# A change to a kernel

A Trainium2 kernel in Tile for eight cores. Each change is traced through the code before it is run; then its result is given, and at the end why.

## The inputs

From the reference program:

~~~python
kernel_name = 'mk_macaron_d1_jaxref_r8_32f7de'
~~~

The reference program's inputs, by name, type and shape, before any split over the cores:

~~~text
L0_attn_x: bfloat16 [8, 512, 128]
L0_attn_q_w: bfloat16 [128, 128]
L0_attn_q_b: bfloat16 [128]
L0_attn_kv_w: bfloat16 [128, 256]
L0_attn_kv_b: bfloat16 [256]
L0_attn_o_w: bfloat16 [128, 128]
L0_attn_o_b: bfloat16 [128]
L0_ffn_ln_gamma: bfloat16 [128]
L0_ffn_ln_beta: bfloat16 [128]
L0_ffn_abel_w: bfloat16 [128, 128]
L0_ffn_abel_b: bfloat16 [128]
L0_ffn_moe_gate_w: bfloat16 [128, 8]
L0_ffn_moe_gate_b: bfloat16 [8]
L0_ffn_ew1: bfloat16 [8, 128, 256]
L0_ffn_eb1: bfloat16 [8, 256]
L0_ffn_ew2: bfloat16 [8, 256, 128]
L0_ffn_eb2: bfloat16 [8, 128]
L0_ffn_gens: bfloat16 [3, 128, 128]
L0_ffn_gc_w: bfloat16 [256, 1]
L0_ffn_gc_b: bfloat16 [1]
~~~

## The kernel

This version passes the check below.

~~~python
import math
import ml_dtypes
import numpy as np
from concourse import bass, mybir
F32 = mybir.dt.float32
BF = mybir.dt.bfloat16
HF = mybir.dt.float16
AF = mybir.ActivationFunctionType
ALU = mybir.AluOpType
AX = mybir.AxisListType
P = 128
T = 512
NT = 4
NH = 16
HD = 8
E = 8
EPS = 1e-5
SQ = 2
LAT = 0.13
_S177 = math.sqrt(177.0)
X3 = 2.0 / 3.0
X1 = X3 * (1 + _S177) / 88
X2 = X3 * (1 + _S177) / 352
X4 = (-271 + 29 * _S177) / (315 * X3)
X5 = 11 * (-1 + _S177) / (1260 * X3)
X6 = 11 * (-9 + _S177) / (5040 * X3)
X7 = (89 - _S177) / (5040 * X3 * X3)
Y2 = (857 - 58 * _S177) / 630
def input_shard_spec():
    return {"L0_attn_x": (("core_a", "core_b", "hbm"), None, None)}
class K:
    pass
def _consts():
    k = np.arange(P)
    ca = np.zeros((P, 2 * P), np.float16)
    ca[:, 0:P] = np.eye(P)
    ca[:, P:] = k[:, None] <= k[None, :]
    t = np.arange(T)
    cb = np.zeros((19, 3, 512), np.float32)
    cb[0:3, 0] = np.stack([np.ones(T), (t // 16) * 16, t % 16])
    for i in range(16):
        cb[3 + i, 0] = (t % 256) // 16 == i
    slope = np.arange(1, NH + 1) / NH
    cq = cb[:, 1].reshape(19, NH, 32)
    ck = cb[:, 2].reshape(19, NH, 32)
    cq[0, :, 10] = slope
    cq[0, :, 11] = slope
    cq[1, :, 8] = -1
    cq[2, :, 9] = -1
    ck[0, :, 8] = slope
    ck[0, :, 9] = slope
    ck[1, :, 10] = 1
    ck[2, :, 11] = 1
    for i in range(16):
        cq[3 + i, :, 12 + i] = 1
        ck[3 + i, :, 12:12 + i] = -30000.0
    return ca, cb.reshape(19, 1536).astype(np.float16)
def kernel(tc, ins, outs):
    with tc.sbuf_pool(name="w", bufs=1) as wp, tc.sbuf_pool(name="act", bufs=1) as ap, \
         tc.sbuf_pool(name="rot", bufs=2) as rp, tc.psum_pool(name="ps", bufs=1) as pp:
        _Kernel(tc, ins, outs, wp, ap, rp, pp).build()
class _Kernel:
    def __init__(self, tc, ins, outs, wp, ap, rp, pp):
        self.tc, self.nc, self.out = tc, tc.nc, outs[0]
        self.I = {k[3:]: v for k, v in ins.items()}
        self.wp, self.ap, self.rp, self.pp = wp, ap, rp, pp
        self.ev, self.parked, self.now, self.sn, self.pf = {}, {}, 0.0, 0, 0.55e-3
    def m(self, shape, dt, name):
        return self.pp.tile(shape, dt, name=name, tag="m", bufs=4)
    def s(self, shape, dt, name):
        return self.pp.tile(shape, dt, name=name, tag="s", bufs=2)
    def fire(self, name):
        self.ev[name] = self.now
        for st in self.parked.pop(name, []):
            st[0] = max(st[0], self.now)
            self.live.append(st)
    def spawn(self, g, bias=0.0):
        self.feed([self.now, bias + self.bias, self.count, g, None])
        self.count += 1
    def feed(self, st):
        while True:
            keep = self.now, self.bias
            self.now, self.bias = st[0], st[1]
            v = next(st[3], None)
            self.now, self.bias = keep
            if v is None:
                return
            if isinstance(v, str):
                if v not in self.ev:
                    self.parked.setdefault(v, []).append(st)
                    st[4] = None
                    return
                st[0] = max(st[0], self.ev[v])
            elif isinstance(v, tuple):
                st[4] = v
                self.live.append(st)
                return
            else:
                st[0] += v
    def run(self, stages):
        self.live, self.count, self.bias, free = [], 0, 0.0, {}
        for t, bias, g in stages:
            self.now = t
            self.spawn(g, bias)
        while self.live:
            go = lambda st: max(st[0], free.get(st[4][0], 0.0)) if st[4] else st[0]
            st = min(self.live, key=lambda st: (go(st) + st[1], st[2]))
            self.live.remove(st)
            if st[4]:
                eng, dur = st[4]
                free[eng] = go(st) + dur
                st[0] = free[eng] + LAT
            self.feed(st)
        assert not self.parked, list(self.parked)
    def pe(self, cols):
        return ("P", cols * self.pf)
    def sslot(self):
        self.sn += 1
        if self.sn > 2:
            yield "s%d" % (self.sn - 2)
    def gelu(self, **kw):
        self.nc.scalar.activation(func=AF.Gelu, **kw)
    def exp(self, **kw):
        self.nc.scalar.activation(func=AF.Exp, **kw)
    def loads(self):
        nc, I, wp = self.nc, self.I, self.wp
        row = lambda a: a.rearrange("(o p) -> o p", o=1)
        ca_np, cb_np = _consts()
        wt = lambda shape, name, dt=BF: wp.tile(shape, dt, name=name)
        self.x = x = self.ap.tile([P, 2, 2, P], BF, name="x")
        xr = I["attn_x"][0].rearrange("(h p t) c -> p h t c", h=2, t=2)
        ca = wt([P, 2 * P], "ca", HF)
        self.ew1, self.ew2 = ew1, ew2 = wt([P, E, 2 * P], "ew1"), wt([P, E, 2, P], "ew2")
        self.brow = brow = wt([1, 3 * P + 32], "brow")
        gw, gens = wt([P, E], "gw"), wt([P, 3, P], "gens")
        self.gcab, self.gcb = gcab, gcb = wt([P, P], "gcab"), wt([P, 1], "gcb")
        self.eb2, self.abw = eb2, abw = wt([E, P], "eb2"), wt([P, P], "abw")
        rows, erow = wt([4, P], "rows"), wt([E, P, 2], "erow")
        self.warm = warm = wp.tile([P, 1], F32, name="warm")
        nc.vector.memset(warm[:], 0.0)
        nc.scalar.activation(out=warm[:], in_=warm[:], func=AF.Gelu)
        self.dum = wt([P, P], "dum")
        nc.vector.memset(self.dum[:], 0.0)
        self.ones = ones = wp.tile([1, P], BF, name="ones")
        nc.vector.memset(ones[:], 1.0)
        self.mhalf = wp.tile([P, NT], F32, name="mhalf")
        nc.vector.memset(self.mhalf[:], -0.5)
        idx = nc.vector.partition_id() % 3
        w1 = lambda a, b: nc.sync.dma_start(out=ew1[:, a:b], in_=I["ffn_ew1"][a:b].rearrange("e p h -> p e h"))
        w2 = lambda a, b: nc.sync.dma_start(out=ew2[:, a:b], in_=I["ffn_ew2"][a:b].rearrange("e (p c) d -> p e c d", c=2))
        nc.sync.dma_start(out=x[:, 0], in_=xr[:, 0])
        nc.sync.dma_start(out=ca[:], in_=nc.inline_tensor(ca_np, "ca_c")[:, :])
        nc.sync.dma_start(out=gens[:], in_=I["ffn_gens"].rearrange("n p c -> p n c"))
        nc.sync.dma_start(out=x[:, 1], in_=xr[:, 1])
        nc.gpsimd.dma_start(out=rows[0:1, :], in_=row(I["ffn_ln_gamma"]))
        nc.gpsimd.dma_start(out=rows[1:2, :], in_=row(I["ffn_ln_beta"]))
        nc.gpsimd.dma_start(out=rows[2:4, :], in_=I["ffn_gc_w"].rearrange("(c p) o -> (c o) p", p=P))
        self.gbb = gbb = wt([P, E], "gbb")
        nc.gpsimd.dma_start(out=gbb[:], in_=row(I["ffn_moe_gate_b"]).broadcast_to([P, E]))
        nc.sync.dma_start(out=erow[:], in_=I["ffn_eb1"].rearrange("e (p c) -> e p c", c=2))
        w1(0, 2)
        nc.sync.dma_start(out=gw[:], in_=I["ffn_moe_gate_w"][:, :])
        w2(0, 2)
        w1(2, 4)
        nc.sync.dma_start(out=eb2[:], in_=I["ffn_eb2"][:, :])
        w2(2, 4)
        w1(4, 8)
        w2(4, 8)
        sd = nc.sync.dma_start
        sd(out=abw[:], in_=I["ffn_abel_w"][:, :])
        sd(out=brow[:, 0:P], in_=row(I["ffn_abel_b"]))
        sd(out=gcab[:], in_=I["ffn_gc_w"][0:P].rearrange("p o -> o p").broadcast_to([P, P]))
        sd(out=gcb[:], in_=row(I["ffn_gc_b"]).broadcast_to([P, 1]))
        self.qw, self.kvw, self.ow = qw, kvw, ow = wt([P, P], "qw"), wt([P, 2 * P], "kvw"), wt([P, P], "ow")
        self.cb, self.qbr = cb, qbr = wt([19, 3, 512], "cb", HF), wt([1, 2, P], "qbr")
        sd(out=qw[:], in_=I["attn_q_w"][:, :])
        sd(out=kvw[:], in_=I["attn_kv_w"][:, :])
        sd(out=cb[:].rearrange("p a b -> p (a b)"), in_=nc.inline_tensor(cb_np, "cb_c")[:, :])
        sd(out=qbr[:, 0, :], in_=row(I["attn_q_b"]))
        sd(out=qbr[:, 1, :], in_=row(I["attn_kv_b"][0:P]))
        sd(out=brow[:, P + 32:2 * P + 32], in_=row(I["attn_kv_b"][P:2 * P]))
        sd(out=ow[:], in_=I["attn_o_w"][:, :])
        sd(out=brow[:, 2 * P + 32:3 * P + 32], in_=row(I["attn_o_b"]))
        self.identb = ca[:, 0:P]
        self.idx, self.gens = idx, gens
        self.ident = wp.tile([P, P], F32, name="ident")
        nc.scalar.copy(out=self.ident[:], in_=self.identb)
        self.cols = wp.tile([P, 20], F32, name="cols")
        self.gw32 = wp.tile([P, E], F32, name="gw32")
        self.tri = wp.tile([P, P], BF, name="tri")
        self.erow, self.rows, self.gw, self.ca = erow, rows, gw, ca
        self.Rb = wp.tile([P, P + 1], HF, name="Rb")
    def cols_stage(self):
        nc = self.nc
        yield self.pe(200)
        ct = self.m([P, 20], F32, "ct")
        for c in range(2):
            nc.tensor.matmul(ct[:, 8 * c:8 * c + 8], lhsT=self.erow[:, :, c], rhs=self.identb[0:E, 0:E], start=True, stop=True)
        nc.tensor.matmul(ct[:, 16:20], lhsT=self.rows[:], rhs=self.identb[0:4, 0:4], start=True, stop=True)
        yield "A", 0.17
        nc.scalar.copy(out=self.cols[:], in_=ct[:])
        nc.scalar.copy(out=self.gw32[:], in_=self.gw[:])
        self.fire("cols")
    def attn_consts(self):
        nc, wp = self.nc, self.wp
        yield "G", 0.23
        nc.gpsimd.tensor_copy(out=self.tri[:], in_=self.ca[:, P:2 * P])
        sc = 1.0 / math.sqrt(HD)
        self.qwp = wp.tile([P, NH, 32], HF, name="qwp")
        self.kwp = wp.tile([P, NH, 32], HF, name="kwp")
        self.vaug = self.ap.tile([P, NT, NH, 16], HF, name="vaug")
        yield "G", 0.455
        nc.gpsimd.memset(self.qwp[:], 0.0)
        yield "G", 0.455
        nc.gpsimd.memset(self.kwp[:], 0.0)
        yield "G", 0.88
        nc.gpsimd.memset(self.vaug[:], 1.0)
        yield 3.0
        hd = lambda a: a.rearrange("p (h d) -> p h d", d=HD)
        self.crhs = self.cb[:, 0, :]
        self.cq = self.cb[:, 1, :].rearrange("p (h d) -> p h d", d=32)
        self.ck = self.cb[:, 2, :].rearrange("p (h d) -> p h d", d=32)
        yield "G", 0.257
        nc.gpsimd.tensor_scalar(out=self.qwp[:, :, 0:HD], in0=hd(self.qw[:]), scalar1=sc, scalar2=0.0, op0=ALU.mult, op1=ALU.add)
        yield "G", 0.23
        nc.gpsimd.tensor_copy(out=self.kwp[:, :, 0:HD], in_=hd(self.kvw[:, 0:P]))
        yield "G", 0.49
        nc.gpsimd.tensor_scalar(out=self.cq[0:1, :, 0:HD], in0=hd(self.qbr[:, 0, :]), scalar1=sc, scalar2=0.0, op0=ALU.mult, op1=ALU.add)
        nc.gpsimd.tensor_copy(out=self.ck[0:1, :, 0:HD], in_=hd(self.qbr[:, 1, :]))
        self.fire("consts")
    def attn_rows(self):
        nc = self.nc
        self.cqk = self.ap.tile([P, 4, 2, T], HF, name="cqk")
        yield "consts"
        yield "eF"
        def evac(g, i, ps):
            yield "A", 0.478
            nc.scalar.copy(out=self.cqk[:, g, i, :], in_=ps[:])
            self.fire("cqk%d_%d" % (g, i))
        for g in range(4):
            for i, c_ in enumerate((self.cq, self.ck)):
                if g > 0:
                    yield "cqk%d_%d" % (g - 1, i)
                yield self.pe(T)
                ps = self.m([P, T], F32, "cps")
                nc.tensor.matmul(ps[:], lhsT=c_[:, 4 * g:4 * g + 4, :].rearrange("p a b -> p (a b)"), rhs=self.crhs, start=True, stop=True)
                self.spawn(evac(g, i, ps), 0.2)
    def expm(self):
        nc, wp, tc = self.nc, self.wp, self.tc
        t2 = lambda n: wp.tile([P, 2, P], F32, name=n)
        stt = nc.vector.scalar_tensor_tensor
        g, rA, tA, l0 = t2("g32"), t2("ex_rA"), t2("ex_tA"), t2("ex_l0")
        u, a2, l, r, t0 = t2("ex_u"), t2("ex_a2"), t2("ex_l"), t2("ex_r"), t2("ex_t")
        yield "V", 0.135
        nc.vector.tensor_scalar(out=g[:, 0, :], in0=self.gens[:, bass.ds(self.idx, 1), :].rearrange("p o c -> p (o c)"),
                                scalar1=2.0 ** -SQ, scalar2=None, op0=ALU.mult)
        yield "P", 0.21
        tp = self.m([P, P], F32, "ext")
        nc.tensor.transpose(tp[:], g[:, 0, :], self.ident[:])
        yield "A", 0.16
        nc.scalar.copy(out=g[:, 1, :], in_=tp[:])
        self.fire("ex_g")
        def prod(l, r):
            ps = self.m([P, 2, P], F32, "exps")
            nc.tensor.matmul(ps[:, 0, :], lhsT=l[:, 1, :], rhs=r[:, 0, :], start=True, stop=True)
            nc.tensor.matmul(ps[:, 1, :], lhsT=r[:, 0, :], rhs=l[:, 1, :], start=True, stop=True)
            return ps
        def low():
            yield "G", 0.257
            i4 = wp.tile([P, P], F32, name="ex_i4")
            nc.gpsimd.tensor_scalar(out=i4[:], in0=self.ident[:], scalar1=X4, scalar2=0.0, op0=ALU.mult, op1=ALU.add)
            yield "G", 0.363
            nc.gpsimd.tensor_scalar(out=rA[:], in0=g[:], scalar1=X5, scalar2=0.0, op0=ALU.mult, op1=ALU.add)
            yield "G", 0.82
            for k in range(2):
                nc.gpsimd.tensor_tensor(out=rA[:, k, :], in0=rA[:, k, :], in1=i4[:], op=ALU.add)
            self.fire("ex_rA0")
            yield "G", 0.82
            for k in range(2):
                nc.gpsimd.tensor_tensor(out=tA[:, k, :], in0=g[:, k, :], in1=self.ident[:], op=ALU.add)
            yield "ex_a2"
            yield "V", 0.335
            stt(out=tA[:], in0=a2[:], scalar=Y2, in1=tA[:], op0=ALU.mult, op1=ALU.add)
            self.fire("ex_tA")
        def square(a2p):
            yield "A", 0.264
            nc.scalar.copy(out=a2[:], in_=a2p[:])
            self.fire("ex_a2")
            yield "G", 0.363
            nc.gpsimd.tensor_scalar(out=l0[:], in0=a2[:], scalar1=X3, scalar2=0.0, op0=ALU.mult, op1=ALU.add)
            yield "ex_rA0"
            yield "V", 0.335
            stt(out=rA[:], in0=a2[:], scalar=X6, in1=rA[:], op0=ALU.mult, op1=ALU.add)
            self.fire("ex_rA")
        self.spawn(low())
        yield "P", 0.6
        a2p = prod(g, g)
        self.spawn(square(a2p))
        yield "V", 0.335
        stt(out=u[:], in0=a2p[:], scalar=X2 / X1, in1=g[:], op0=ALU.mult, op1=ALU.add)
        yield "ex_a2"
        yield "P", 0.53
        a4p = prod(a2, u)
        yield "ex_rA"
        yield "V", 0.67
        stt(out=l[:], in0=a4p[:], scalar=X1, in1=l0[:], op0=ALU.mult, op1=ALU.add)
        stt(out=r[:], in0=a4p[:], scalar=X7 * X1, in1=rA[:], op0=ALU.mult, op1=ALU.add)
        yield "P", 0.53
        a8p = prod(l, r)
        yield "ex_tA"
        yield "V", 0.335
        nc.vector.tensor_tensor(out=t0[:], in0=a8p[:], in1=tA[:], op=ALU.add)
        cur = t0
        for s_ in range(SQ - 1):
            yield "P", 0.53
            ps = prod(cur, cur)
            yield "V", 0.331
            cur = t2("ex_s%d" % s_)
            nc.vector.tensor_copy(out=cur[:], in_=ps[:])
        yield "P", 0.53
        ps = prod(cur, cur)
        yield "V", 0.2
        send = wp.tile([P, P], F32, name="ex_send")
        nc.vector.tensor_copy(out=send[:], in_=ps[:, bass.ds((2 - self.idx) // 2, 1), :].rearrange("p o c -> p (o c)"))
        yield "G", 0.1
        allE = wp.tile([P, 8, P], F32, name="allE")
        with tc.collective(replica_groups=[list(range(8))], shared_outs=[allE[:]], sems=1) as cc:
            (recv,) = cc.sems
            cc.remote_dma_broadcast_einops(allE[:], send[:], remote_sem=recv, repeat="R p f -> S p R f")
            cc.wait_inc(recv, 16, acquire=[allE[:]])
        yield 4.6
        yield "P", 0.27
        vps = self.m([P, P], F32, "vps")
        nc.tensor.matmul(vps[:], lhsT=allE[:, 1, :], rhs=allE[:, 0, :], start=True, stop=True)
        yield "V", 0.2
        v = wp.tile([P, P], F32, name="ex_v")
        nc.vector.tensor_copy(out=v[:], in_=vps[:])
        yield "P", 0.53
        rps = self.m([P, 2, P], F32, "rps")
        nc.tensor.matmul(rps[:, 1, :], lhsT=allE[:, 2, :], rhs=v[:], start=True, stop=True)
        nc.tensor.matmul(rps[:, 0, :], lhsT=v[:], rhs=allE[:, 2, :], start=True, stop=True)
        yield "V", 0.2
        rT = wp.tile([P, P], F32, name="rT")
        nc.vector.tensor_copy(out=rT[:], in_=rps[:, 1, :])
        yield "P", 0.14
        rg = self.m([P, 1], F32, "rg")
        nc.tensor.matmul(rg[:], lhsT=rT[:], rhs=self.cols[:, 19:20], start=True, stop=True)
        yield "A", 0.16
        nc.scalar.copy(out=self.Rb[:, 0:P], in_=rps[:, 0, :])
        yield "V", 0.07
        nc.vector.tensor_copy(out=self.Rb[:, P:P + 1], in_=rg[:])
        self.fire("R")
    def stats(self, xin):
        nc = self.nc
        mv = self.rp.tile([P, 2, 2], F32, name="mv", bufs=4)
        st = self.rp.tile([P, 2, 6], F32, name="st", bufs=3)
        for t in range(2):
            nc.vector.bn_stats(out=st[:, t, :], in_=xin[:, t, :])
        for t in range(2):
            nc.vector.bn_aggr(out=mv[:, t, :], in_=st[:, t, :])
        return mv
    def rsqrt_affine(self, mv, a, b, name):
        nc = self.nc
        v = self.rp.tile([P, 2], F32, name="v_" + name)
        r = self.rp.tile([P, 2], F32, name="r_" + name)
        nc.vector.tensor_scalar(out=v[:], in0=mv[:, :, 1], scalar1=a, scalar2=b, op0=ALU.mult, op1=ALU.add)
        yield "G", 0.68
        nc.gpsimd.tensor_tensor(out=r[:], in0=v[:], in1=self.mhalf[:, 0:2], op=ALU.pow)
        return r
    def ffn_tiles(self, nt, n):
        ap = self.ap
        F = K()
        F.nt, F.n = nt, n
        F.xnT = ap.tile([P, nt, P], HF, name="xnT" + n)
        F.xnf = ap.tile([P, nt, P], F32, name="xnf" + n)
        F.w = ap.tile([P, nt, E], F32, name="wgt" + n)
        F.wb = ap.tile([P, nt, E], HF, name="wb" + n)
        F.base = ap.tile([P, nt, P], F32, name="base" + n)
        F.ab = ap.tile([P, nt, P], HF, name="ab" + n)
        F.agl = ap.tile([P, nt], F32, name="agl" + n)
        F.ms = ap.tile([P, nt, P], HF, name="ms" + n)
        return F
    def ffn_norm(self, F, xin, t0, ev):
        nc, rp = self.nc, self.rp
        n = F.n + str(t0)
        yield "V", 0.85
        mv = self.stats(xin)
        rr = yield from self.rsqrt_affine(mv, 1.0 + EPS, EPS * EPS, "rr")
        yield "V", 0.512
        z = rp.tile([P, 2, P], F32, name="zf")
        for t in range(2):
            nc.vector.tensor_scalar(out=z[:, t, :], in0=xin[:, t, :], scalar1=mv[:, t, 0:1], scalar2=rr[:, t:t + 1],
                                    op0=ALU.subtract, op1=ALU.mult)
        self.spawn(self.ffn_base(F, xin, t0, mv), 0.25)
        yield self.pe(700)
        zt = self.m([P, 2, P], F32, "zt")
        for t in range(2):
            nc.tensor.transpose(zt[:, t, :], z[:, t, :], self.ident[:])
        yield "cols"
        g, b = self.cols[:, 16:17], self.cols[:, 17:18]
        xnT, xnf = F.xnT[:, t0:t0 + 2], F.xnf[:, t0:t0 + 2]
        def half():
            if F.nt == 4:
                yield "A", 0.451
                nc.scalar.activation(out=xnT, in_=zt[:], func=AF.Identity, scale=g, bias=b)
            else:
                yield "V", 0.452
                nc.vector.tensor_scalar(out=xnT, in0=zt[:], scalar1=g, scalar2=b, op0=ALU.mult, op1=ALU.add)
            self.fire("xnT" + n)
        self.spawn(half())
        yield "V", 0.452
        nc.vector.tensor_scalar(out=xnf, in0=zt[:], scalar1=g, scalar2=b, op0=ALU.mult, op1=ALU.add)
        self.fire("xnf" + n)
    def ffn_base(self, F, xin, t0, mv):
        nc, rp = self.nc, self.rp
        yield "V", 0.07
        r = yield from self.rsqrt_affine(mv, 1.0, EPS, "r")
        ca = rp.tile([P, 2], F32, name="ca_")
        cb = rp.tile([P, 2], F32, name="cb_")
        yield "G", 0.65
        nc.gpsimd.tensor_scalar(out=ca[:], in0=r[:], scalar1=0.5, scalar2=1.0, op0=ALU.mult, op1=ALU.add)
        nc.gpsimd.tensor_tensor(out=cb[:], in0=r[:], in1=mv[:, :, 0], op=ALU.mult)
        nc.gpsimd.tensor_scalar(out=cb[:], in0=cb[:], scalar1=-0.5, scalar2=0.0, op0=ALU.mult, op1=ALU.add)
        for t in range(2):
            yield "G", 0.42
            nc.gpsimd.tensor_scalar(out=F.base[:, t0 + t, :], in0=xin[:, t, :], scalar1=ca[:, t:t + 1], scalar2=cb[:, t:t + 1],
                                    op0=ALU.mult, op1=ALU.add)
        self.fire("base%s%d" % (F.n, t0))
    def ffn_gate(self, F):
        nc, rp, nt = self.nc, self.rp, F.nt
        lg = None
        for h in range(nt // 2):
            yield "xnf%s%d" % (F.n, 2 * h)
            for t in range(2 * h, 2 * h + 2):
                yield self.pe(300 if nt == 4 else 500)
                if lg is None:
                    lg = self.m([P, nt, E], F32, "lg")
                nc.tensor.matmul(lg[:, t, :], lhsT=F.xnf[:, t, :], rhs=self.gw32[:], start=True, stop=True)
        yield "V", 0.1 + 0.077 * nt + 0.3
        l = rp.tile([P, nt, E], F32, name="l%d" % nt)
        nc.vector.tensor_tensor(out=l[:], in0=lg[:], in1=self.gbb[:].unsqueeze(1).to_broadcast([P, nt, E]), op=ALU.add)
        m8 = rp.tile([P, nt, 8], F32, name="m8%d" % nt)
        for t in range(nt):
            nc.vector.max(out=m8[:, t, :], in_=l[:, t, :])
        th = rp.tile([P, nt], F32, name="th%d" % nt)
        w2 = rp.tile([P, nt], F32, name="w2%d" % nt)
        nc.vector.tensor_tensor(out=th[:], in0=m8[:, :, 0], in1=m8[:, :, 1], op=ALU.subtract)
        yield "A", 0.1
        nc.scalar.activation(out=th[:], in_=th[:], func=AF.Tanh, scale=0.5)
        yield "V", 0.85
        w = F.w
        wa = rp.tile([P, nt, E], F32, name="wa%d" % nt)
        bc = lambda a: a.to_broadcast([P, nt, E])
        tt = nc.vector.tensor_tensor
        tt(out=wa[:], in0=l[:], in1=bc(m8[:, :, 0:1]), op=ALU.is_ge)
        tt(out=w[:], in0=l[:], in1=bc(m8[:, :, 1:2]), op=ALU.is_ge)
        nc.vector.tensor_scalar(out=w2[:], in0=th[:], scalar1=-0.5, scalar2=0.5, op0=ALU.mult, op1=ALU.add)
        tt(out=wa[:], in0=wa[:], in1=bc(th[:].unsqueeze(2)), op=ALU.mult)
        tt(out=w[:], in0=w[:], in1=bc(w2[:].unsqueeze(2)), op=ALU.mult)
        tt(out=w[:], in0=w[:], in1=wa[:], op=ALU.add)
        nc.vector.tensor_copy(out=F.wb[:], in_=w[:])
        self.fire("w" + F.n)
        if nt == 2:
            yield "start" + F.n
        yield self.pe(128 * nt)
        wt = self.m([E, nt, P], HF, "wt")
        for t in range(nt):
            nc.tensor.transpose(wt[:, t, :], F.wb[:, t, :], self.identb)
        yield "V", 0.08 + 0.063 * nt
        wT = rp.tile([E, nt, P], HF, name="wT%d" % nt)
        nc.vector.tensor_copy(out=wT[:], in_=wt[:])
        yield self.pe(128 * nt)
        F.mt = self.m([P, nt, P], F32, "mt")
        nc.tensor.matmul(F.mt[:].rearrange("p t c -> p (t c)"), lhsT=self.eb2[:], rhs=wT[:].rearrange("p t c -> p (t c)"),
                         start=True, stop=False)
        self.fire("mt" + F.n)
    def ffn_experts(self, F, after):
        nc, rp, nt, n = self.nc, self.rp, F.nt, F.n
        K_ = 4 // nt
        U = E // K_
        W = nt * P
        for h in range(nt // 2):
            yield "xnT%s%d" % (n, 2 * h)
        if after:
            yield after
        xn = F.xnT[:].rearrange("p t c -> p (t c)")
        F.p, F.folds = {}, 0
        for u in list(range(3)) + ["abel"] + list(range(3, U)):
            yield from self.sslot()
            s_ev = "s%d" % self.sn
            if u == "abel":
                yield self.pe(2 * W)
                abp = self.s([P, nt, P], F32, "abp")
                self.bias_rows(abp, 0, nt)
                for t in range(nt):
                    nc.tensor.matmul(abp[:, t, :], lhsT=F.xnT[:, t, :], rhs=self.abw[:], start=False, stop=t == nt - 1)
                self.spawn(self.ffn_abel(F, abp, s_ev))
                continue
            yield self.pe(2 * K_ * W)
            hp = self.s([P, K_, 2, W], F32, "hp")
            for k in range(K_):
                e = K_ * u + k
                for c in range(2):
                    nc.tensor.matmul(hp[:, k, c, :], lhsT=self.ew1[:, e, :].rearrange("p (j c) -> p c j", c=2)[:, c, :], rhs=xn,
                                     start=True, stop=True)
            self.spawn(self.ffn_unit(F, u, hp, s_ev))
            if u == 0:
                self.fire("start" + n)
        self.fire("e" + n)
    def ffn_unit(self, F, u, hp, s_ev):
        nc, rp, nt, n = self.nc, self.rp, F.nt, F.n
        K_ = 4 // nt
        U = E // K_
        yield "A", 2 * K_ * (0.145 + 0.107 * nt)
        h = rp.tile([P, K_, 2, nt * P], HF, name="h", bufs=6)
        for k in range(K_):
            e = K_ * u + k
            for c in range(2):
                self.gelu(out=h[:, k, c, :], in_=hp[:, k, c, :], bias=self.cols[:, 8 * c + e:8 * c + e + 1])
        self.fire(s_ev)
        if n == "F" and u == U - 1:
            yield "A", 1.4
            self.exp(out=self.warm[:], in_=self.warm[:])
        yield self.pe(1024)
        eo = self.m([P, K_, nt, P], F32, "eo")
        for k in range(K_):
            for t in range(nt):
                for c in range(2):
                    nc.tensor.matmul(eo[:, k, t, :], lhsT=h[:, k, c, t * P:(t + 1) * P], rhs=self.ew2[:, K_ * u + k, c, :],
                                     start=(c == 0), stop=(c == 1))
        yield "w" + n
        yield "V", 0.602
        p = rp.tile([P, K_, nt, P], HF, name="p", bufs=8)
        wv = F.w[:, :, K_ * u:K_ * u + K_].rearrange("p t e -> p e t").unsqueeze(3).to_broadcast([P, K_, nt, P])
        nc.vector.tensor_tensor(out=p[:], in0=eo[:], in1=wv, op=ALU.mult)
        F.p[u] = p
        self.fire("p%s%d" % (n, u))
        if u < U - 2:
            if u % 2 == 0:
                return
            yield "p%s%d" % (n, u - 1)
            yield "G", 1.105
            acc = rp.tile([P, K_, nt, P], HF, name="acc")
            nc.gpsimd.tensor_tensor(out=acc[:], in0=F.p[u - 1][:], in1=p[:], op=ALU.add)
            p = acc
        yield "mt" + n
        yield self.pe(512)
        F.folds += 1
        last = F.folds == (U - 2) // 2 + 2
        for k in range(K_):
            for t in range(nt):
                nc.tensor.matmul(F.mt[:, t, :], lhsT=p[:, k, t, :], rhs=self.identb, start=False,
                                 stop=(last and k == K_ - 1 and t == nt - 1))
        if last:
            for h in range(nt // 2):
                yield "A", 0.27
                nc.scalar.copy(out=F.ms[:, 2 * h:2 * h + 2], in_=F.mt[:, 2 * h:2 * h + 2])
                self.fire("ms%s%d" % (n, 2 * h))
    def ffn_abel(self, F, abp, s_ev):
        nc, rp, nt = self.nc, self.rp, F.nt
        yield "A", 0.05 + 0.107 * nt
        self.gelu(out=F.ab[:], in_=abp[:])
        self.fire(s_ev)
        yield "G", 0.1 + 0.26 * nt
        tmp = rp.tile([P, nt, P], F32, name="tmp%d" % nt, bufs=1)
        nc.gpsimd.tensor_tensor(out=tmp[:], in0=F.ab[:], in1=self.gcab[:].unsqueeze(1).to_broadcast([P, nt, P]), op=ALU.mult)
        yield "V", 0.25 + 0.134 * nt
        nc.vector.tensor_reduce(out=F.agl[:], in_=tmp[:], axis=AX.X, op=ALU.add)
        nc.vector.tensor_scalar(out=F.agl[:], in0=F.agl[:], scalar1=self.gcb[:], scalar2=0.5, op0=ALU.add, op1=ALU.mult)
        self.fire("agl" + F.n)
    def ffn_tail(self, F, t0, xout, done):
        nc, rp = self.nc, self.rp
        yield "R"
        yield "ms%s%d" % (F.n, t0)
        yield self.pe(258)
        mo = self.m([P, 2, P + 1], F32, "mo")
        for t in range(2):
            nc.tensor.matmul(mo[:, t, :], lhsT=F.ms[:, t0 + t, :], rhs=self.Rb[:], start=True, stop=True)
        gl = rp.tile([P, 2], F32, name="gl")
        gm = rp.tile([P, 2], F32, name="gm")
        ga = rp.tile([P, 2], F32, name="ga")
        yield "agl" + F.n
        yield "base%s%d" % (F.n, t0)
        yield "A", 0.29
        for t in range(2):
            nc.scalar.activation(out=gl[:, t:t + 1], in_=mo[:, t, P:P + 1], func=AF.Tanh, scale=0.5, bias=F.agl[:, t0 + t:t0 + t + 1])
        yield "V", 0.73
        nc.vector.tensor_scalar(out=ga[:], in0=gl[:], scalar1=-0.25, scalar2=0.25, op0=ALU.mult, op1=ALU.add)
        nc.vector.tensor_scalar(out=gm[:], in0=gl[:], scalar1=0.25, scalar2=0.25, op0=ALU.mult, op1=ALU.add)
        for t in range(2):
            base = F.base[:, t0 + t, :]
            nc.vector.scalar_tensor_tensor(out=base, in0=F.ab[:, t0 + t, :], scalar=ga[:, t:t + 1], in1=base,
                                           op0=ALU.mult, op1=ALU.add)
        yield "V", 0.53
        for t in range(2):
            nc.vector.scalar_tensor_tensor(out=xout[:, t, :], in0=mo[:, t, 0:P], scalar=gm[:, t:t + 1], in1=F.base[:, t0 + t, :],
                                           op0=ALU.mult, op1=ALU.add)
        self.fire(done)
    def attn_pre(self, xin, hf, ev):
        nc, rp, ap = self.nc, self.rp, self.ap
        yield ev
        yield "V", 0.85
        mv = self.stats(xin)
        r = yield from self.rsqrt_affine(mv, 1.0, EPS, "ra")
        yield "V", 0.512
        z = rp.tile([P, 2, P], HF, name="za")
        for t in range(2):
            nc.vector.tensor_scalar(out=z[:, t, :], in0=xin[:, t, :], scalar1=mv[:, t, 0:1], scalar2=r[:, t:t + 1],
                                    op0=ALU.subtract, op1=ALU.mult)
        yield "P", 0.3
        zt = self.m([P, 2, P], HF, "zta")
        for t in range(2):
            nc.tensor.transpose(zt[:, t, :], z[:, t, :], self.identb)
        yield "V", 0.331
        xT = rp.tile([P, 2 * P], HF, name="xT")
        nc.vector.tensor_copy(out=xT[:].rearrange("c (p t) -> c t p", t=2), in_=zt[:])
        xT_time = self.now
        self.pf = 0.84e-3
        def evac(g, qk):
            yield "cqk%d_0" % g
            yield "cqk%d_1" % g
            yield "V", 0.602
            qkt = ap.tile([P, 2, 256], HF, name="qkt%d_%d" % (g, hf))
            nc.vector.tensor_tensor(out=qkt[:], in0=qk[:], in1=self.cqk[:, g, :, hf * 256:hf * 256 + 256], op=ALU.add)
            self.qk[hf].append(qkt)
            self.fire("qk%d_%d" % (g, hf))
        def values(vp):
            out, in_ = self.vaug[:, 2 * hf:2 * hf + 2, :, 0:HD], vp[:].rearrange("p t (h d) -> p t h d", d=HD)
            if hf == 0:
                yield "A", 0.264
                nc.scalar.copy(out=out, in_=in_)
            else:
                yield "V", 0.331
                nc.vector.tensor_copy(out=out, in_=in_)
            self.fire("v%d" % hf)
        for g in range(4):
            if g > 1:
                yield "qk%d_%d" % (g - 2, hf)
            yield self.pe(512)
            qk = self.m([P, 2, 256], F32, "qk")
            for i, w_ in enumerate((self.qwp, self.kwp)):
                nc.tensor.matmul(qk[:, i, :], lhsT=w_[:, 4 * g:4 * g + 4, :].rearrange("p a b -> p (a b)"), rhs=xT[:], start=True, stop=True)
            self.spawn(evac(g, qk))
            if g == 0:
                yield self.pe(700)
                vp = self.m([P, 2, P], F32, "vp")
                self.bias_rows(vp, P + 32, 2)
                for t in range(2):
                    nc.tensor.matmul(vp[:, t, :], lhsT=xT[:, t * P:(t + 1) * P], rhs=self.kvw[:, P:2 * P], start=False, stop=t == 1)
                self.spawn(values(vp))
    def attn_core(self):
        nc, rp = self.nc, self.rp
        chunks = [(hf, hp, kh) for hf in range(2) for hp in range(NH // 2) for kh in range(hf + 1)]
        loc, done = {}, [0, 0]
        def pv(hf, hp):
            for jj in range(2):
                h = 2 * hp + jj
                for qi in range(2):
                    last = 2 * hf + qi
                    for i in range(last + 1):
                        tl, off = loc[hf, hp, i]
                        o = off + qi * P
                        nc.tensor.matmul(self.yp[hf][:, h, qi, 0:9], lhsT=tl[:, jj, o:o + P], rhs=self.vaug[:, i, h, 0:9],
                                         start=(i == 0), stop=(i == last))
        def chunk(n, sp, s_ev):
            hf, hp, kh = chunks[n]
            diag = kh == hf
            w = 384 if diag else 512
            yield "A", 0.691 if diag else 0.904
            pt = rp.tile([P, 2, T], BF, name="pt", bufs=10)
            self.exp(out=pt[:, :, 0:w], in_=sp[:, :, 0:w])
            self.fire(s_ev)
            for kk in range(2):
                loc[hf, hp, 2 * kh + kk] = (pt, 256 * kk - (P * kk if diag else 0))
            if n == len(chunks) - 1:
                self.pf = 0.55e-3
                self.fire("c1")
            if not diag:
                return
            d = pt[:].rearrange("p j (k q) -> p j k q", k=2)[:, :, :, 0:P]
            pool = hf == 0 and hp % 2 == 0
            yield ("G", 1.107) if pool else ("V", 0.335)
            (nc.gpsimd if pool else nc.vector).tensor_tensor(
                out=d, in0=d, in1=self.tri[:].unsqueeze(1).unsqueeze(1).to_broadcast([P, 2, 2, P]), op=ALU.mult)
            yield "v%d" % hf
            yield "P", 0.25 if hf == 0 else 0.47
            if done[hf] == 0:
                self.yp[hf] = self.m([P, NH, 2, 16], F32, "yp")
            done[hf] += 1
            pv(hf, hp)
            if done[hf] == NH // 2:
                self.fire("y%d" % hf)
        for n, (hf, hp, kh) in enumerate(chunks):
            g, j0 = hp // 2, 2 * (hp % 2)
            diag = kh == hf
            K_ = 28 if diag else 12
            yield "qk%d_%d" % (g, hf)
            yield from self.sslot()
            s_ev = "s%d" % self.sn
            yield "P", 0.43 if diag else 0.53
            sp = self.s([P, 2, T], F32, "sp")
            for kk in range(2):
                q0 = P * kk if diag else 0
                for jj in range(2):
                    r = 32 * (j0 + jj)
                    nc.tensor.matmul(sp[:, jj, 256 * kk:256 * kk + 256 - q0], lhsT=self.qk[kh][g][r:r + K_, 1, kk * P:(kk + 1) * P],
                                     rhs=self.qk[hf][g][r:r + K_, 0, q0:256], start=True, stop=True)
            self.spawn(chunk(n, sp, s_ev))
    def attn_post(self, hf, xin, xout, done):
        nc, rp = self.nc, self.rp
        yield "y%d" % hf
        yp = self.yp[hf]
        yield "V", 0.8
        rs = rp.tile([P, NH, 2], F32, name="rs")
        nc.vector.reciprocal(out=rs[:], in_=yp[:, :, :, 8])
        yn = rp.tile([P, 2, NH, HD], HF, name="yn")
        for t in range(2):
            nc.vector.tensor_tensor(out=yn[:, t], in0=yp[:, :, t, 0:HD], in1=rs[:, :, t:t + 1].to_broadcast([P, NH, HD]), op=ALU.mult)
        yield "P", 0.25
        yt = self.m([P, 2, P], HF, "yt")
        for t in range(2):
            nc.tensor.transpose(yt[:, t, :], yn[:, t].rearrange("p h d -> p (h d)"), self.identb)
        yield "V", 0.2
        yT = rp.tile([P, 2 * P], HF, name="yT")
        nc.vector.tensor_copy(out=yT[:], in_=yt[:].rearrange("p t c -> p (t c)"))
        yield "P", 0.53
        op_ = self.m([P, 2, P], F32, "op_")
        self.bias_rows(op_, 2 * P + 32, 2)
        yv = yT[:].rearrange("c (p t) -> c t p", t=2)
        for t in range(2):
            nc.tensor.matmul(op_[:, t, :], lhsT=yv[:, t, :], rhs=self.ow[:], start=False, stop=t == 1)
        yield "V", 0.335
        nc.vector.tensor_tensor(out=xout, in0=op_[:], in1=xin, op=ALU.add)
        self.fire(done)
    def gather(self, xo, hf, ev):
        nc, tc = self.nc, self.tc
        yield ev
        yield "G", 0.1
        every = self.ap.tile([P, 8, 2 * P], BF, name="every%d" % hf)
        with tc.collective(replica_groups=[list(range(8))], shared_outs=[every[:]], sems=1) as cc:
            (recv,) = cc.sems
            cc.remote_dma_broadcast_einops(every[:], xo[:].rearrange("p t c -> p (t c)"), remote_sem=recv, repeat="R p f -> S p R f")
            cc.wait_inc(recv, 16, acquire=[every[:]])
        o = self.out[:, hf * 256:hf * 256 + 256, :].rearrange("r (p t) c -> p r (t c)", t=2)
        for q in range(2):
            nc.sync.dma_start(out=o[:, 4 * q:4 * q + 4], in_=every[:, 4 * q:4 * q + 4])
    def build(self):
        with self.tc.manual_schedule():
            self.plan()
    def bias_rows(self, ps, o, nt):
        self.nc.tensor.matmul(ps[:], lhsT=self.ones[:], rhs=self.brow[:, o:o + P].unsqueeze(1).to_broadcast([1, nt, P]),
                              start=True, stop=False)
    def dummy(self, since, until):
        if since:
            yield since
        d = self.m([P, P], F32, "dump")
        while until not in self.ev:
            yield "P", 0.43 if self.now < 5.2 else 0.24
            for _ in range(4):
                self.nc.tensor.matmul(d[:], lhsT=self.dum[:], rhs=self.dum[:], start=True, stop=True)
    def plan(self):
        ap = self.ap
        self.qk, self.yp = [[], []], {}
        self.loads()
        x0 = self.x
        x1 = [ap.tile([P, 2, P], F32, name="x1_%d" % h) for h in range(2)]
        x2 = [ap.tile([P, 2, P], F32, name="x2_%d" % h) for h in range(2)]
        xo = [ap.tile([P, 2, P], BF, name="xo_%d" % h) for h in range(2)]
        F, GA, GB = self.ffn_tiles(4, "F"), self.ffn_tiles(2, "A"), self.ffn_tiles(2, "B")
        G = (GA, GB)
        def second(h):
            yield "x2_%d" % h
            yield from self.ffn_norm(G[h], x2[h], 0, None)
        st = [(2.4 + 1.4 * h, 0.0, self.ffn_norm(F, x0[:, h], 2 * h, None)) for h in range(2)]
        st += [(3.4, 0.0, self.expm()), (4.9, 0.0, self.cols_stage()), (0.0, 0.0, self.ffn_experts(F, None)), (0.0, 0.0, self.ffn_gate(F)),
               (7.0, 0.5, self.attn_consts()), (0.0, 0.3, self.attn_rows())]
        for h in range(2):
            st += [(0.0, 0.4 * h, self.ffn_tail(F, 2 * h, x1[h], "x1_%d" % h)),
                   (0.0, 0.0 * h, self.attn_pre(x1[h], h, "x1_%d" % h))]
        st += [(0.0, 0.0, self.attn_core())]
        for h in range(2):
            st += [(0.0, 0.0 * h, self.attn_post(h, x1[h][:], x2[h][:], "x2_%d" % h)),
                   (0.0, 0.0 * h, second(h)),
                   (0.0, 0.0 * h, self.ffn_gate(G[h])),
                   (0.0, 0.0, self.ffn_experts(G[h], "c1" if h == 0 else "eA")),
                   (0.0, 0.0, self.ffn_tail(G[h], 0, xo[h], "xo%d" % h)),
                   (0.0, 0.0, self.gather(xo[h], h, "xo%d" % h))]
        st += [(0.4, 0.1, self.dummy(None, "startF"))]
        self.run(st)
~~~

## The check

Each version is built for the chip and then run in the instruction-level simulator with its race detector on. The run must end, and the outputs must be finite and agree with the reference within bounds. A version can fail by a data race, a semaphore race, a deadlock, NaN or inf, wrong values, a read of memory that it has not written, or a refusal by the build. The simulator fills memory that was never written with NaN and refuses most reads of bytes that still belong to an earlier tile. Tile gives a tile its slot at its first write; tiles of one tag take their slots in the order in which the code first writes them, while other ready work may be reordered; a deadlock over slots is found when the kernel is built. The race detector takes semaphore waits and drains, with what follows from them, as order. Queue order serves between TensorE's matmuls and transposes, except in the row-tile case below; on another engine it does not order a compute instruction's write after an earlier compute instruction's read, whatever the distance. It also counts as data races, when nothing orders them, two engines on one PSUM bank and 32-partition quadrant, reads included; two matmuls from different row tiles of one tiling mode into one bank and quadrant; and two Pool instructions in which different Q7 cores both read or both write the same 16 partitions, the cores being counted from each operand's start partition. A wait on an engine's compute instruction covers its earlier compute instructions. Most reads of SBUF or PSUM bytes last written under another tensor's name are refused, padding included.

## Change 1, to the kernel above

~~~diff
--- before.py
+++ after.py
@@ -521,6 +521,8 @@
         if n == "F" and u == U - 1:
             yield "A", 1.4
             self.exp(out=self.warm[:], in_=self.warm[:])
+        if nt == 2 and u > 1:
+            yield "p%s%d" % (n, u - 2)
         yield self.pe(1024)
         eo = self.m([P, K_, nt, P], F32, "eo")
         for k in range(K_):
@@ -779,9 +781,9 @@
                    (0.0, 0.0 * h, self.attn_pre(x1[h], h, "x1_%d" % h))]
         st += [(0.0, 0.0, self.attn_core())]
         for h in range(2):
-            st += [(0.0, 0.0 * h, self.attn_post(h, x1[h][:], x2[h][:], "x2_%d" % h)),
-                   (0.0, 0.0 * h, second(h)),
-                   (0.0, 0.0 * h, self.ffn_gate(G[h])),
+            st += [(0.0, -0.5 * h, self.attn_post(h, x1[h][:], x2[h][:], "x2_%d" % h)),
+                   (0.0, -0.5 * h, second(h)),
+                   (0.0, -0.5 * h, self.ffn_gate(G[h])),
                    (0.0, 0.0, self.ffn_experts(G[h], "c1" if h == 0 else "eA")),
                    (0.0, 0.0, self.ffn_tail(G[h], 0, xo[h], "xo%d" % h)),
                    (0.0, 0.0, self.gather(xo[h], h, "xo%d" % h))]
~~~

### Trace

1. Hunks, in order.
 - Hunk 1, in `ffn_unit`: for `nt == 2 and u > 1`, a `yield "p%s%d" % (n, u - 2)` before the PE slot that writes `eo` (tag `m`, 4 PSUM slots). No instruction is added; the emission order changes.
 - Hunk 2, in `plan`: bias 0.0*h becomes -0.5*h for `attn_post`, `second` and `ffn_gate` of h = 1. Spawned children inherit it. Tags touched through order include `m`, and the rotating SBUF tags `rs`, `yn`, `yT`, `zf`, `l2`, `m82`, `wT2`.

2. Does the new event ever fire? With nt = 2, `K_ = 4 // nt` = 2 and U = 4. Units 0 and 1 do not wait; unit 2 waits for pA0 and unit 3 for pA1 (B likewise). `self.fire("p%s%d" % (n, u))` runs after `yield "w" + n` and the V multiply. Units 0 and 1 need only their own `eo` and w. In `ffn_gate`, `self.fire("w" + F.n)` stands before `yield "start" + F.n`, so w does not hang on the experts. The fire also precedes the fold's `yield "mt" + n`. No generator cycle, and `assert not self.parked` holds.

3. Could the s slots stall behind the new wait? `self.fire(s_ev)` comes straight after the gelus, ahead of the new yield. So `sslot` for the following expert unit is not held by it, and `eA` still fires after the fourth hp plus abel.

4. Fold counting under changed order: for U = 4, `last = F.folds == (U - 2) // 2 + 2` = 3. Unit 0 returns; unit 1 folds the pair; units 2 and 3 fold alone: three. The third emitted sets `stop` on its final matmul and then copies `ms`. Whichever unit is third, the sum is complete. `mt` opens its own bank with `start=True`, and every fold waits for event `mt`.

5. Bank size: `eo` is 2*2*128 fp32 = 2048 bytes, one bank. Four `m` banks plus two `sp`/`hp` tiles of 4096 bytes make 8 banks, unchanged.

6. Can the m slots deadlock? Start of A: `c1` fires, unit 0 fires `startA`, then wt and mtA are written. Live: yp1, mtA, eoA0, eoA1: four. Next is either eoA2 or yt. eoA2 now cannot be emitted until the pA0 multiply has been emitted, which frees eoA0. yt follows the `yn` reads, the last readers of yp1, so it can have that slot. lgA was read long before.

7. Middle: mtA, two eo's and one tile of B's chain. yt, then op_, zt, lg each come after the V read of the one before (`yT`, the x2 add, `xnf`). zt has a second reader, `half()`, also on V; its inputs are zt and `cols`, so its own inputs need no later PE write.

8. Could the -0.5 put a V instruction ahead of a multiply that frees a slot it needs? Say yT goes before pA1. yT reads yt, already emitted with a slot that came from yp1 or from pA0's eo. V then reaches pA1. Every V instruction reads tiles whose writes were emitted before it, and the eo readers need only w, written earlier on V. No circular wait appears.

9. End of A: mtB needs `startB`, which needs `eA`. Worst set: mtA, eoA2, eoA3 and wtB; wT's copy is emitted before mtB, freeing wtB. Then eoB0 is a fifth tile; it waits for the pA2 multiply, which reads w of A and eoA2, both ahead. The mtA folds sit later on PE, but no tile must have mtA's slot while eo slots circulate. moA comes after `ms`, which ends mtA.

10. SBUF rotation: `p` has 8 slots, and A plus B give exactly 8 tiles after F's. `h` has 6; hB2 takes a slot of A whose eo matmuls are on PE without need of hB2. A and B give two `l2`, `m82` and `wT2` tiles for two slots. `rs`, `yn`, `yT` likewise have two tiles.

11. Scheduler arithmetic: `min` over `go(st) + st[1]` takes a negative bias; `free[eng] = go(st) + dur` uses the unbiased time. Only order moves. Data dependencies and semaphores are Tile's, and the two row tiles of each `sp` write different banks, so no race arises here from reordering; the cross-core gathers keep emission order xo0 then xo1 on every core, since all run one plan.

12. Weighing: no new bytes, operands or values. The riskiest point is slot pressure in tag `m` once mtA and mtB are both held; the line `yield "p%s%d" % (n, u - 2)` caps each group's outstanding eo tiles at two and closes it on the orders traced. A slot deadlock from an exact order not simulated by hand is the residual risk. Forecast: it passes.

Verdict before the run: it passes the check (chance of passing: 83 in 100).

### Result

The version passed the check.

## Why change 1 passed

A near version deadlocked:

~~~text
concourse.bass_interp.DeadlockException: Deadlock detected!
Tile wt_1322 (needed by I-1323, InstMatmult from kernel.py::468) is waiting for a slot of tag 'm' of pool 'ps' (bufs=4); all of that tag's slots are held by eo_1228, eo_1263, eo_1303, mt_1191.
If the tiles on a line above must be live at the same time, raise bufs= for their tag or give some of them another tag.
Core 0, ins I-1324, InstMatmult from kernel.py::468 deadlocked waiting for instruction I-1323, InstMatmult from kernel.py::468 to start in instruction I-1324
Core 0, ins I-1326, InstTensorCopy from kernel.py::471 deadlocked waiting for instruction I-1323, InstMatmult from kernel.py::468 to complete in instruction I-1326
[cut]
~~~

From that version to this one:

~~~diff
--- before.py
+++ after.py
@@ -522,4 +522,6 @@
             yield "A", 1.4
             self.exp(out=self.warm[:], in_=self.warm[:])
+        if nt == 2 and u > 1:
+            yield "p%s%d" % (n, u - 2)
         yield self.pe(1024)
         eo = self.m([P, K_, nt, P], F32, "eo")
~~~

The weak place is tag `m`, with four slots. Hunk 2 gives the second half's `attn_post`, `second` and `ffn_gate` a bias of -0.5, so their PE and V work can be emitted ahead of the multiplies that read `eo`. An `eo` slot comes free only through `nc.vector.tensor_tensor(out=p[:], in0=eo[:], in1=wv, op=ALU.mult)`.

The near version has those biases without hunk 1. There `eo_1228`, `eo_1263`, `eo_1303` and `mt_1191` hold all four slots, and `wt_1322`, needed by I-1323, finds none. The copy I-1326, `nc.vector.tensor_copy(out=wT[:], in_=wt[:])`, waits for I-1323. Any one of the three multiplies would have freed a slot, so all three are still to run, likely behind that copy on V, and likely the `mt` is the first half's, still waiting for folds. The message does not print those links.

Hunk 1, `yield "p%s%d" % (n, u - 2)`, emits unit u's `eo` only after the multiply of unit u - 2 is emitted. A group then has at most two `eo` tiles whose multiply is still to be emitted. With `mt` that is three of four slots, leaving one for the other half's chain. The limit is per group, so the build's passing, not the line alone, settles the order where the groups meet. Four slots come from the code, the full set from the message.

On a chip. No chip run of this version is shown, and a pass in the simulator leaves that open.

The trace in hindsight. Steps 6 and 12 decided it: they tie the risk to tag `m` and its closing to hunk 1. Step 8 is false in "the eo readers need only w": the multiply also reads `in0=eo[:]`, so it needs PE matmuls that themselves need a slot. Its argument from emission order does not mention the new line and would clear the near version too, which deadlocked with an already emitted `wt` lacking a slot. The pass settles step 12's doubt about an exact order not simulated by hand, including the meeting of the two groups that step 9 took in one order only.

To carry over. When a bias moves one chain ahead of another in a hand-ordered schedule, count the slots of the shared PSUM tag whose freeing reads are not yet emitted; an earlier emitted write may still lack a slot.
